# A change to a kernel

A Trainium2 kernel in raw Bass. Each change is traced through the code before it is run; then its result is given, and at the end why.

## The inputs

From the reference program:

~~~python
kernel_name = 'mk_vit_tower_postln_d1_tok_img1024_r4_4dbc27'
~~~

The reference program's inputs, by name, type and shape:

~~~text
x: float32 [8, 3, 256, 256]
L0_tok_scharr: float32 [2, 1, 3, 3]
L0_attn_Wq: float32 [256, 256]
L0_attn_bq: float32 [256]
L0_attn_Wk: float32 [256, 256]
L0_attn_bk: float32 [256]
L0_attn_Wv: float32 [256, 256]
L0_attn_bv: float32 [256]
L0_ffn_Wr: float32 [256, 8]
L0_ffn_W1: float32 [8, 256, 1024]
L0_ffn_W2: float32 [8, 1024, 256]
~~~

## The kernel

This version passes the check below. Parts that the changes do not touch are left out, as marked.

~~~python
from contextlib import ExitStack
import numpy as np
import concourse.bass as bass
from concourse import mybir
P = 128
ALU = mybir.AluOpType
ACT = mybir.ActivationFunctionType
AX_X = mybir.AxisListType.X
F32 = mybir.dt.float32
F32R = mybir.dt.float32r
BF16 = mybir.dt.bfloat16
U32 = mybir.dt.uint32
# ... lines 13 to 31 left out
):
    B, CH, S, D = x.shape
    E, _, F = W1.shape
    DC, SC, FC = D // P, S // P, F // P
    T = B * S
# ... lines 37 to 48 left out
    with ExitStack() as ctx:
# ... lines 50 to 53 left out
        bank = [ctx.enter_context(nc.psum_tensor(f"bank{i}", [P, 512], F32)) for i in range(8)]
# ... lines 55 to 76 left out
        WCOLS = DC * F + FC * D
        PIECE = WCOLS // 4
        w_raw = sb("w_raw", [P, 2, WCOLS])
        w_hi = sb("w_hi", [P, 2, WCOLS], F32R)
        w_lo = sb("w_lo", [P, 2, WCOLS], F32R)
        VCOLS = D + 2
        attn_hi = w_hi[:, 1, :]
        attn_lo = w_lo[:, 1, :]
# ... lines 85 to 90 left out
        xT_hi, xT_lo = halves(0, 2, DC, S)
        yT_hi, yT_lo = halves(2 * DC * S, DC, S)
        wqk_hi, wqk_lo = halves(3 * DC * S, DC, D)
# ... lines 94 to 99 left out
        assert 2 * PIECE + BAND <= WCOLS
        band_hi, band_lo = [t[:, 0, 2 * PIECE:2 * PIECE + BAND].rearrange("p (t f n) -> p t f n", t=TAPS, f=2)
                            for t in (w_hi, w_lo)]
# ... lines 103 to 110 left out
        edges_abs = tokens_mem[:, 0:4 * D].rearrange("p (c f s) -> p c f s", c=DC, f=2)
        xT = sb("xT", [P, 2, DC, S])
# ... lines 113 to 143 left out
        onehots = sb("onehots", [P, B + 1, E], BF16)
# ... lines 145 to 156 left out
        def hidden_halves(n):
            if n >= FC * (E - 1) + 2:
                c = slice((n % FC) * CAP, (n % FC + 1) * CAP)
                return w_hi[:, E % 2, c], w_lo[:, E % 2, c]
# ... lines 161 to 204 left out
        edges_ready = sem("edges_ready")
        xT_ready = sem("xT_ready")
# ... lines 207 to 214 left out
        xT_hi_ready = sem("xT_hi_ready")
        xT_lo_ready = sem("xT_lo_ready")
# ... lines 217 to 220 left out
        scores_done = sem("scores_done")
# ... lines 222 to 242 left out
        w_hi_ready = sem("w_hi_ready")
        w_lo_ready = sem("w_lo_ready")
# ... lines 245 to 259 left out
        AHEAD_CONV, AHEAD_GRAY = 2, 3
        L = B - 1
        SPLIT_AT, SPLIT_EARLY = 4, 2
# ... lines 263 to 265 left out
        def _(sp):
# ... lines 267 to 271 left out
            def load_first(e):
                if e >= 2:
                    sp.wait_ge(w_lo_ready, 4 * (e - 1))
                sp.dma_start(w_raw[:, e % 2, 0:DC * F].rearrange("p (c f) -> p c f", c=DC),
                             W1[e].rearrange("(c p) f -> p c f", p=P)).then_inc(w_in[e % 2], 16)
            def load_second(e):
                sp.dma_start(w_raw[:, e % 2, DC * F:WCOLS].rearrange("p (c d) -> p c d", c=FC),
# ... lines 279 to 300 left out
            for i in range(B + 2):
# ... lines 302 to 308 left out
                if i + AHEAD_GRAY + 2 < B:
                    load_picture(i + AHEAD_GRAY + 2)
            for i in range(TR):
                sp.wait_ge(rows_out[i], 16 * SC * len(range(i, B, TR)))
# ... lines 313 to 322 left out
            for i in range(2):
                sp.wait_ge(lone_out[i], 16 * (B // 2))
                sp.wait_ge(z_out[i], 16 * NS * (E // 2))
        @block.gpsimd
        def _(pool):
            steps = [0]
            def step(ins):
                steps[0] += 1
                ins.then_inc(pool_step, 1)
            def settle():
                pool.wait_ge(pool_step, steps[0])
            def link(ins):
                step(ins)
                settle()
            link(pool.memset(tap_mask[:, :, :], 0.0))
            for dy in range(TAPS):
                pool.affine_select(out=tap_mask[:, dy], in_=tap_mask[:, dy],
                                   compare_op=ALU.not_equal, fill=1.0, base=TAPS - dy,
                                   pattern=[[-1, SPAN]], channel_multiplier=1).then_inc(mask_ready, 1)
            for half in (gray_hi, gray_lo):
                step(pool.memset(half[:, :, :, 0:1].bitcast(F32), 0.0))
                step(pool.memset(half[:, :, :, PAD_COLS - 1:PAD_COLS].bitcast(F32), 0.0))
            settle()
            link(pool.memset(ident[:, :], 0.0))
            pool.affine_select(out=ident[:, :], in_=ident[:, :], compare_op=ALU.not_equal, fill=1.0,
                               base=0, pattern=[[-1, P]], channel_multiplier=1).then_inc(pool_const, 1)
            link(pool.memset(blank[:, :], 0.0))
            pool.memset(blank[:, D + 1:D + 2].bitcast(U32), NOWHERE).then_inc(pool_const, 1)
            step(pool.memset(causal[:, :], 0.0))
            step(pool.memset(tri[:, :], 1.0))
            step(pool.memset(ones[:, :], 1.0))
            step(pool.memset(onehots[:, 0, :], 0.0))
            step(pool.memset(ymv[:, :, :], 1.0))
            settle()
            step(pool.affine_select(out=causal[:, S - P:S], in_=causal[:, S - P:S], compare_op=ALU.is_ge,
                                    fill=MASKED, base=0, pattern=[[-1, P]], channel_multiplier=1))
            step(pool.affine_select(out=tri[:, :], in_=tri[:, :], compare_op=ALU.is_ge, fill=0.0,
                                    base=0, pattern=[[1, P]], channel_multiplier=-1))
            step(pool.iota(rank[:, :, :], pattern=[[0, SC], [-1, E]], base=E, channel_multiplier=0,
                           allow_small_or_imprecise_dtypes=True))
# ... lines 363 to 378 stand in the diff
                    pool.wait_ge(t_ready, SC * (b - 1))
                link(pool.tensor_tensor(rstd[:, b % 2], ve[:, :], minus_half[:, 0:SC], ALU.pow))
                pool.tensor_tensor(nmr[:, b % 2], nmean[:, :], rstd[:, b % 2], ALU.mult).then_inc(rstd_ready, 1)
            def number_rows(b):
                if b >= TR:
                    pool.wait_ge(rows_out[b % TR], 16 * SC * (b // TR))
                step(pool.tensor_copy(trow[:, b % TR, :, D + 1:D + 2].bitcast(U32),
                                      token_id[:, SC * b:SC * b + SC].unsqueeze(2)))
            def scale_lone(b):
                link(pool.tensor_tensor(v2[:, :], rstd[:, b % 2], rstd[:, b % 2], ALU.mult))
                link(pool.tensor_tensor(v2n[:, :], v2[:, :], mv[:, :, 1], ALU.mult))
                link(pool.tensor_scalar(v2e[:, :], v2n[:, :], 1.0, EPS / 4, ALU.mult, ALU.add))
                if b >= 2:
                    pool.wait_ge(lone_ready, b - 1)
                pool.tensor_tensor(lone_scale[:, b % 2], v2e[:, :], minus_half[:, 0:SC], ALU.pow
                                   ).then_inc(lone_scale_ready, 1)
            def exp_bias(b):
                pool.wait_ge(nmax_ready, SC * (b + 1))
                pool.wait_ge(rowc_ready, b + 1)
                if b >= 1:
                    pool.wait_ge(probs_ready, b)
                link(pool.tensor_tensor(nfull[:, :], nmax[:, :], rowc[:, :], ALU.subtract))
                pool.tensor_tensor(nbias[:, :], nfull[:, :], rowc[:, :], ALU.add).then_inc(nbias_ready, 1)
            def scatter(b):
                pool.wait_ge(slot_ready, b + 1)
                pool.wait_ge(factor_ready, b + 1)
                settle()
                if b == 0:
                    pool.wait_ge(blanked, 16 * BLANKS)
                for s in range(SC):
                    pool.indirect_dma_start(
# ... lines 410 to 437 stand in the diff
            scale_lone(L - 1)
            number_rows(L)
            scale_rows(L)
            scale_lone(L)
            scatter(L - 2)
            scatter(L - 1)
            scatter(L)
            def scale_out(e):
                pool.wait_ge(yvar_ready, e + 1)
                if e >= 2:
                    pool.wait_ge(z_ready, e - 1)
                link(pool.tensor_tensor(yrstd[:, e % 2], yve[:, :], minus_half[:, 0:NS], ALU.pow))
                pool.tensor_tensor(ynmr[:, e % 2], ynmean[:, :], yrstd[:, e % 2], ALU.mult).then_inc(yrstd_ready, 1)
            def scatter_tile(e, j):
                n = SLOTS[j][1]
                pool.indirect_dma_start(
                    out_rows, bass.IndirectOffsetOnAxis(ap=ein[0:n, e, j, D + 1:D + 2].bitcast(U32), axis=0),
                    z[0:n, e % 2, j, :], None, bounds_check=T - 1, oob_is_err=False
                ).then_inc(z_out[e % 2], 16)
            def scatter_out(e):
                if e == 0:
                    for i in range(2):
                        pool.wait_ge(lone_out[i], 16 * (B // 2))
                pool.wait_ge(z_ready, e + 1)
                for j in range(NS):
                    scatter_tile(e, j)
            for e in range(E - 1):
                scale_out(e)
                if e < E - 2:
                    scatter_out(e)
            def scale_last(j):
                e, c = E - 1, slice(j, j + 1)
                pool.wait_ge(yvar_ready, E + j)
                link(pool.tensor_tensor(yrstd[:, e % 2, c], yve[:, c], minus_half[:, c], ALU.pow))
                pool.tensor_tensor(ynmr[:, e % 2, c], ynmean[:, c], yrstd[:, e % 2, c], ALU.mult
                                   ).then_inc(yrstd_ready, 1)
            scale_last(0)
            scatter_out(E - 2)
            for j in range(NS):
                if j + 1 < NS:
# ... lines 478 to 481 left out
        def _(act):
# ... lines 483 to 495 left out
            def edges(b):
                if b >= 1:
                    act.wait_ge(xT_ready, b)
                for c in range(DC):
                    act.wait_ge(conv_done, DC * b + c + 1)
                    act.activation(edges_abs[:, c].rearrange("p f s -> p (f s)"), bank[c][:, :], ACT.Abs
                                   ).then_inc(edges_ready, 1)
            def tokens_high(b):
                act.wait_ge(xT_ready, b + 1)
                if b >= 2:
                    act.wait_ge(scores_done, b - 1)
                act.activation(xT_hi[:, b % 2], xT[:, b % 2], ACT.Copy).then_inc(xT_hi_ready, 1)
            def project_keys(b):
                act.wait_ge(y_done, b + 1)
                if b >= 1:
                    act.wait_ge(scores_done, b)
# ... lines 512 to 557 left out
                                         scale=lone_scale[:, b % 2, s:s + 1])
                ins.then_inc(lone_ready, 1)
            def t_t(b):
                act.wait_ge(tT_done, b + 1)
                if b >= 1:
                    act.wait_ge(logits_done, b)
                act.activation(tT[:, :, :].rearrange("p c s -> p (c s)"), bank[2][:, :], ACT.Copy
                               ).then_inc(tT_ready, 1)
            def route_exp(b):
                act.wait_ge(lsub_ready, b + 1)
                act.activation(lexp[:, :, :], lsub[:, :, :], ACT.Exp).then_inc(lexp_ready, 1)
            def split_high(n):
                e, k = divmod(n, 4)
                c = slice(k * PIECE, (k + 1) * PIECE)
                act.wait_ge(w_in[e % 2], 32 * (e // 2 + 1))
                if e >= 2:
                    act.wait_ge(h_used, FC * (e - 1))
                act.activation(w_hi[:, e % 2, c], w_raw[:, e % 2, c], ACT.Copy).then_inc(w_hi_ready, 1)
            act.dma_start(taps[:, :], bass.AP(scharr.tensor, 0, [[0, 1], [1, TAP_COLS]])).then_inc(taps_in, 16)
            act.wait_ge(scaled_ready, 1)
            act.wait_ge(mask_ready, 1)
            for dx in range(TAPS):
                for f in range(2):
                    tap = f * TAPS * TAPS + dx
                    ins = act.activation(band[:, dx, f, :], tap_mask[:, 0], ACT.Copy, scale=half_taps[:, tap:tap + 1])
                ins.then_inc(part_ready, 1)
            act.wait_ge(first_pix, 16)
            act.activation(red[:, 0, 0], pix[:, 0, 0, 0], ACT.Copy, scale=GRAY[0]).then_inc(first_red, 1)
            act.wait_ge(pix_in[0], 16)
            act.activation(red[:, 0, 1], pix[:, 0, 0, 1], ACT.Copy, scale=GRAY[0]).then_inc(red_ready, 1)
            band_high()
            gray_high(0)
            scale_red(1)
            gray_high(1)
            edges(0)
            act.wait_ge(setup_mm, 1)
            for c in range(DC):
                ins = act.activation(wvT_hi[:, c, 0:D], bank[2][:, c * D:(c + 1) * D], ACT.Copy)
            ins.then_inc(wv_hi_ready, 1)
            tokens_high(0)
            scale_red(2)
            gray_high(2)
            edges(1)
            tokens_high(1)
            act.wait_ge(setup_ev, 2)
            for i in range(L):
                if i >= 2:
                    t_t(i - 2)
                if i >= 1:
                    prob_t(i - 1)
                project_keys(i)
                if i >= 1:
                    tokens_high(i + 1)
                if i >= 2:
                    norm_lone(i - 2)
                    route_exp(i - 2)
                if 0 <= i - SPLIT_AT < SPLIT_EARLY:
                    split_high(i - SPLIT_AT)
                if i == 0:
                    scale_red(AHEAD_GRAY)
                elif i + AHEAD_GRAY < B:
                    scale_red(i + AHEAD_GRAY)
                project_values(i)
                row_constant(i)
                if i >= 1:
                    norm_rows(i - 1)
                if i == L - 1:
                    project_keys(L)
                probs(i)
                if i + AHEAD_GRAY < B:
                    gray_high(i + AHEAD_GRAY)
                if i + AHEAD_CONV < B:
                    edges(i + AHEAD_CONV)
            t_t(L - 2)
            project_values(L)
            row_constant(L)
            prob_t(L - 1)
            probs(L)
            prob_t(L)
            norm_lone(L - 2)
            norm_rows(L - 1)
            t_t(L - 1)
            route_exp(L - 2)
            norm_rows(L)
            route_exp(L - 1)
            t_t(L)
            norm_lone(L - 1)
            route_exp(L)
            norm_lone(L)
            for n in range(SPLIT_EARLY, 4):
                split_high(n)
            def ein_t(e):
                if e >= 2:
                    act.wait_ge(h_done, FC * (e - 1))
                for c, b in enumerate((3, 7)):
                    act.wait_ge(einT_done, DC * e + c + 1)
                    act.activation(einT_hi[:, e % 2, c, :], bank[b][:, 0:CAP], ACT.Copy).then_inc(einT_hi_ready, 1)
# ... lines 655 to 669 left out
            def norm_out(e):
# ... lines 671 to 673 left out
                for j, (_, n) in enumerate(SLOTS):
# ... lines 675 to 696 left out
            for j, (_, n) in enumerate(SLOTS):
# ... lines 698 to 702 left out
        def _(dve):
# ... lines 704 to 712 left out
            def make_gray(b):
                dve.wait_ge(red_ready, b + 1)
                link(dve.scalar_tensor_tensor(red[:, b % 2], pix[:, b % 2, 1], GRAY[1], red[:, b % 2],
                                              ALU.mult, ALU.add))
                dve.scalar_tensor_tensor(red[:, b % 2], pix[:, b % 2, 2], GRAY[2], red[:, b % 2],
                                         ALU.mult, ALU.add).then_inc(gray_ready, 1)
            def gray_low(b):
                dve.wait_ge(gray_hi_ready, b + 1)
                dve.tensor_tensor(gray_lo[:, b % 2, :, 1:D + 1], red[:, b % 2],
                                  gray_hi[:, b % 2, :, 1:D + 1].bitcast(F32), ALU.subtract).then_inc(gray_lo_ready, 1)
            def make_band(dx):
                dve.wait_ge(part_ready, dx + 1)
                for dy in range(1, TAPS):
                    for f in range(2):
                        tap = (f * TAPS + dy) * TAPS + dx
                        ins = dve.scalar_tensor_tensor(band[:, dx, f, :], tap_mask[:, dy], half_taps[:, tap:tap + 1],
                                                       band[:, dx, f, :], ALU.mult, ALU.add)
                        if dx < TAPS - 1 or dy < TAPS - 1:
                            step(ins)
                        else:
                            ins.then_inc(band_ready, 1)
                    if dy < TAPS - 1:
                        settle()
            dve.memset(one_row[:, :], 1.0).then_inc(row_ready, 1)
            dve.wait_ge(taps_spread, 1)
            dve.tensor_scalar(half_taps[:, :], bank[4][:, 0:TAP_COLS], 0.5, None, ALU.mult).then_inc(scaled_ready, 1)
            dve.wait_ge(mask_ready, TAPS)
            dve.wait_ge(scaled_ready, 1)
            for dx in range(TAPS):
                make_band(dx)
            dve.wait_ge(pool_const, 1)
            dve.wait_ge(first_red, 1)
            link(dve.scalar_tensor_tensor(red[:, 0, 0], pix[:, 0, 1, 0], GRAY[1], red[:, 0, 0], ALU.mult, ALU.add))
            step(dve.scalar_tensor_tensor(red[:, 0, 0], pix[:, 0, 2, 0], GRAY[2], red[:, 0, 0], ALU.mult, ALU.add))
            dve.wait_ge(red_ready, 1)
            link(dve.scalar_tensor_tensor(red[:, 0, 1], pix[:, 0, 1, 1], GRAY[1], red[:, 0, 1], ALU.mult, ALU.add))
            dve.scalar_tensor_tensor(red[:, 0, 1], pix[:, 0, 2, 1], GRAY[2], red[:, 0, 1],
                                     ALU.mult, ALU.add).then_inc(gray_ready, 1)
            gray_low(0)
            dve.wait_ge(band_hi_ready, 1)
            dve.tensor_tensor(band_lo[:, :, :, :], band[:, :, :, :], band_hi[:, :, :, :].bitcast(F32), ALU.subtract
# ... lines 754 to 759 stand in the diff
                if b == 0 and s == 0:
                    dve.wait_ge(consts_in, 32)
                ins = dve.tensor_tensor(xb[:, b % 2, s, :], bank[2][:, s * D:(s + 1) * D], bvb[:, :], ALU.add)
                step(ins) if s < SC - 1 else ins.then_inc(xb_ready, 1)
            def keys_low(b):
                dve.wait_ge(yT_hi_ready, b + 1)
                for c in range(DC):
                    ins = dve.scalar_tensor_tensor(yT_lo[:, c, :], bank[3][:, c * S:(c + 1) * S],
                                                   key_bias[:, c:c + 1], yT_hi[:, c, :].bitcast(F32),
                                                   ALU.add, ALU.subtract)
                    if c < DC - 1:
                        step(ins)
                ins.then_inc(yT_ready, 1)
            def softmax_max(b):
                dve.wait_ge(scores_done, b + 1)
                if b >= 1:
                    dve.wait_ge(probs_ready, b)
                for s in range(SC):
                    n = (s + 1) * P
                    dve.tensor_tensor_reduce(score[:, s, 0:n], bank[6][:, s * S:s * S + n],
                                             causal[:, S - n:S], -SCALE, -MASKED, ALU.add, ALU.min,
                                             nmax[:, s:s + 1]).then_inc(nmax_ready, 1)
            def softmax_sum(b):
                dve.wait_ge(probs_ready, b + 1)
                step(dve.reciprocal(rinv[:, b % 2, :], psumr[:, b % 2, :]))
            def attend(b):
                dve.wait_ge(attn_done, b + 1)
                settle()
                dve.wait_ge(xb_ready, b + 1)
                if b >= 2:
                    dve.wait_ge(t_ready, SC * (b - 1))
                for s in range(SC):
                    dve.scalar_tensor_tensor(resid[:, b % 2, s, :], bank[5][:, s * D:(s + 1) * D],
                                             rinv[:, b % 2, s:s + 1], xb[:, b % 2, s, :], ALU.mult, ALU.add
                                             ).then_inc(resid_ready, 1)
                for s in range(SC):
                    dve.wait_ge(resid_ready, SC * b + s + 1)
                    step(dve.bn_stats(stats[:, s, :], resid[:, b % 2, s, :]))
                if b >= 1:
                    dve.wait_ge(lone_scale_ready, b)
# ... lines 800 to 804 left out
                dve.tensor_scalar(ve[:, :], mv[:, :, 1], EPS, None, ALU.add).then_inc(var_ready, 1)
            def route(b):
                dve.wait_ge(logits_done, b + 1)
                logits = route_bank(b)[:, LOGITS:LOGITS + SC * E].rearrange("p (s e) -> p s e", e=E)
                link(dve.tensor_reduce(lmax[:, :], logits, AX_X, ALU.max))
                peak = lmax[:, :].unsqueeze(2).broadcast_to([P, SC, E])
                step(dve.tensor_tensor(hit[:, :, :], logits, peak, ALU.is_equal))
                dve.tensor_tensor(lsub[:, :, :], logits, peak, ALU.subtract).then_inc(lsub_ready, 1)
                settle()
                link(dve.tensor_tensor(hrank[:, :, :], hit[:, :, :], rank[:, :, :], ALU.mult))
                link(dve.tensor_reduce(best[:, b % 2], hrank[:, :, :], AX_X, ALU.max))
                dve.tensor_tensor(onehot[:, b % 2], rank[:, :, :],
                                  best[:, b % 2].unsqueeze(2).broadcast_to([P, SC, E]), ALU.is_equal
                                  ).then_inc(onehot_ready, 1)
            def tally(b):
                dve.wait_ge(onehot_ready, b + 1)
                link(dve.tensor_tensor(onehots[:, b + 1, :], onehots[:, b, :], onehot[:, b % 2, 0, :], ALU.add))
                link(dve.tensor_tensor(onehots[:, b + 1, :], onehots[:, b + 1, :], onehot[:, b % 2, 1, :],
                                       ALU.add))
            def factor(b):
                dve.wait_ge(lexp_ready, b + 1)
                link(dve.tensor_reduce(lsum[:, :], lexp[:, :, :], AX_X, ALU.add))
                dve.reciprocal(trow[:, b % TR, :, D], lsum[:, :]).then_inc(factor_ready, 1)
            def assign(b):
                dve.wait_ge(count_done, b + 1)
                dve.wait_ge(onehot_ready, b + 1)
                count = route_bank(b)[:, COUNTS:COUNTS + SC * E].rearrange("p (s e) -> p s e", e=E)
                step(dve.tensor_tensor(mine[:, :, :], onehot[:, b % 2], count, ALU.mult))
                step(dve.tensor_scalar(base[:, :], best[:, b % 2], -float(CAP), float(E * CAP - 1),
                                       ALU.mult, ALU.add))
                settle()
                link(dve.tensor_reduce(place[:, :], mine[:, :, :], AX_X, ALU.add))
                step(dve.tensor_scalar(over[:, :], place[:, :], float(CAP), float(NOWHERE), ALU.is_gt, ALU.mult))
                step(dve.tensor_tensor(basep[:, :], base[:, :], place[:, :], ALU.add))
                settle()
                if b >= TR:
                    dve.wait_ge(rows_out[b % TR], 16 * SC * (b // TR))
                dve.tensor_tensor(slot[:, b % TR, :], basep[:, :], over[:, :], ALU.add).then_inc(slot_ready, 1)
            dve.wait_ge(setup_mm, 2)
            link(dve.tensor_copy(wqk_hi.rearrange("p a b -> p (a b)"), bank[3][:, :]))
            dve.tensor_tensor(wqk_lo.rearrange("p a b -> p (a b)"), bank[3][:, :],
                              wqk_hi.bitcast(F32).rearrange("p a b -> p (a b)"), ALU.subtract
                              ).then_inc(setup_ev, 1)
            dve.wait_ge(wv_hi_ready, 1)
# ... lines 849 to 860 stand in the diff
            step(dve.tensor_copy(key_bias[:, :], bank[4][:, 0:DC]))
            step(dve.tensor_scalar(bias_dot[:, :], bank[4][:, 2 * DC:2 * DC + 1], SCALE, None, ALU.mult))
            settle()
            dve.tensor_tensor(wvT_lo[:, :, D:VCOLS], biases, wvT_hi[:, :, D:VCOLS].bitcast(F32),
                              ALU.subtract).then_inc(setup_ev, 1)
            make_gray(2)
            gray_low(2)
# ... lines 868 to 873 stand in the diff
                    attend(i - 1)
                if i >= 2:
                    factor(i - 2)
                    tally(i - 2)
                residual_in(i, 0)
                residual_in(i, 1)
                softmax_max(i)
                if i == L - 1:
                    keys_low(L)
                if i >= 2:
                    assign(i - 2)
# ... lines 885 to 892 stand in the diff
            attend(L - 1)
            softmax_sum(L)
            attend(L)
            route(L - 2)
            tally(L - 2)
            factor(L - 2)
            route(L - 1)
            tally(L - 1)
            assign(L - 2)
            factor(L - 1)
            assign(L - 1)
# ... lines 904 to 915 stand in the diff
                    ins = dve.tensor_tensor(einT_lo[:, e % 2, c, :], bank[b][:, 0:CAP],
                                            einT_hi[:, e % 2, c, :].bitcast(F32), ALU.subtract)
                    ins.then_inc(einT_ready, 1)
            def hidden(e, j):
                n = FC * e + j
                dve.wait_ge(h_hi_ready, n + 1)
                hi, lo = hidden_halves(n)
                dve.scalar_tensor_tensor(lo, bank[n % 2][:, 0:CAP], 0.0, hi.bitcast(F32), ALU.max, ALU.subtract
                                         ).then_inc(h_ready, 1)
            def expert_out(e):
                if e >= 2:
                    dve.wait_ge(z_ready, e - 1)
                dve.wait_ge(turned, e + 1)
                for j, (_, n) in enumerate(SLOTS):
                    at, o = TURNED[j]
                    dve.scalar_tensor_tensor(y[0:n, e % 2, j, :], bank[at][0:n, o:o + D],
                                             ein[0:n, e, j, D:D + 1], ein[0:n, e, j, 0:D],
                                             ALU.mult, ALU.add).then_inc(y_ready, 1)
            def expert_stats(e):
                for j, (_, n) in enumerate(SLOTS):
                    dve.wait_ge(y_ready, NS * e + j + 1)
                    step(dve.bn_stats(ystats[0:n, j, :], y[0:n, e % 2, j, :]))
            def expert_var(e):
                if e >= 1:
                    dve.wait_ge(yrstd_ready, e)
                settle()
                for j, (_, n) in enumerate(SLOTS):
                    step(dve.bn_aggr(ymv[0:n, j, :], ystats[0:n, j, :]))
                settle()
# ... lines 945 to 951 stand in the diff
            for e in range(E):
                for j in range(FC):
                    hidden(e, j)
                    if e >= 1:
                        if j in (0, 1):
                            split_low(4 * e + 2 + j)
                        if j == 3:
                            expert_out(e - 1)
                        if j == (7 if e < E - 1 else 4):
                            expert_stats(e - 1)
                        if j == (7 if e < E - 1 else 5):
                            expert_var(e - 1)
                    if e + 1 < E:
                        if j in (4, 6):
                            split_low(4 * (e + 1) + (j - 4) // 2)
                        if j == 5:
                            ein_t(e + 1)
            e = E - 1
            dve.wait_ge(yrstd_ready, e)
            for j, (_, n) in enumerate(SLOTS):
                dve.wait_ge(last_done, j + 1)
                dve.scalar_tensor_tensor(y[0:n, e % 2, j, :], bank[LAST_BANKS[j]][0:n, 0:D],
                                         ein[0:n, e, j, D:D + 1], ein[0:n, e, j, 0:D],
                                         ALU.mult, ALU.add).then_inc(y_ready, 1)
                dve.wait_ge(y_ready, NS * e + j + 1)
                link(dve.bn_stats(ystats[0:n, j, :], y[0:n, e % 2, j, :]))
                link(dve.bn_aggr(ymv[0:n, j, :], ystats[0:n, j, :]))
                step(dve.tensor_scalar(ynmean[:, j:j + 1], ymv[:, j, 0:1], -1.0, None, ALU.mult))
                dve.tensor_scalar(yve[:, j:j + 1], ymv[:, j, 1:2], EPS, None, ALU.add).then_inc(yvar_ready, 1)
                settle()
        @block.tensor
        def _(pe):
            def product(to, a, b, first, last):
                (ah, al), (bh, bl) = a, b
                pe.matmul(to, ah, bh, start=first, stop=False)
                pe.matmul(to, ah, bl, start=False, stop=False)
                return pe.matmul(to, al, bh, start=False, stop=last)
            def setup():
                pe.wait_ge(attn_w_in, 16 * 3)
                pe.wait_ge(pool_const, 1)
# ... lines 992 to 1016 left out
            def convolve(b):
                pe.wait_ge(gray_hi_ready, b + 1)
                for c in range(DC):
                    if b >= 1:
                        pe.wait_ge(edges_ready, DC * (b - 1) + c + 1)
# ... lines 1022 to 1034 left out
            def project_keys(b):
                pe.wait_ge(xT_lo_ready, b + 1)
                if b >= 1:
                    pe.wait_ge(rowc_ready, b)
                for c in range(DC):
                    for k in range(DC):
                        w = slice(c * P, (c + 1) * P)
                        ins = product(bank[3][:, c * S:(c + 1) * S], (wqk_hi[:, k, w], wqk_lo[:, k, w]),
                                      (xT_hi[:, b % 2, k, :], xT_lo[:, b % 2, k, :]), k == 0, k == DC - 1)
                ins.then_inc(y_done, 1)
            def tokens_as_rows(b):
                if b >= 2:
                    pe.wait_ge(tT_ready, b - 1)
                for s in range(SC):
                    for c in range(DC):
                        ins = pe.transpose(bank[2][:, s * D + c * P:s * D + (c + 1) * P],
                                           xT[:, b % 2, c, s * P:(s + 1) * P], ident[:, :])
                ins.then_inc(xnat_done, 1)
            def project_values(b):
                pe.wait_ge(yT_ready, b + 1)
                for s, (at, o) in enumerate(((3, 0), (4, VALUES))):
# ... lines 1056 to 1061 left out
                    t = slice(s * P, (s + 1) * P)
                    for k in range(DC):
                        ins = product(bank[at][:, o:o + VCOLS], (xT_hi[:, b % 2, k, t], xT_lo[:, b % 2, k, t]),
                                      (wvT_hi[:, k, :], wvT_lo[:, k, :]), k == 0, k == DC - 1)
                ins.then_inc(v_done, 1)
            def scores(b):
                if b >= 1:
                    pe.wait_ge(nmax_ready, SC * b)
                for s in range(SC):
                    n = (s + 1) * P
                    for k in range(DC):
                        q = slice(s * P, (s + 1) * P)
                        ins = product(bank[6][:, s * S:s * S + n], (yT_hi[:, k, q], yT_lo[:, k, q]),
                                      (xT_hi[:, b % 2, k, 0:n], xT_lo[:, b % 2, k, 0:n]), k == 0, k == DC - 1)
                ins.then_inc(scores_done, 1)
# ... lines 1077 to 1080 left out
                pe.transpose(bank[7][:, 2 * P:3 * P], prob[:, 1, P:2 * P], ident[:, :]).then_inc(pT_done, 1)
            def attend(b):
                pe.wait_ge(probT_ready, b + 1)
                if b >= 1:
                    pe.wait_ge(resid_ready, SC * b)
                pe.matmul(bank[5][:, 0:D], probT[:, 0:P], val[:, b % 2, 0, :], start=True, stop=True)
                pe.matmul(bank[5][:, D:2 * D], probT[:, P:2 * P], val[:, b % 2, 0, :], start=True, stop=False)
                pe.matmul(bank[5][:, D:2 * D], probT[:, 2 * P:3 * P], val[:, b % 2, 1, :], start=False, stop=True
                          ).then_inc(attn_done, 1)
            def turn(b):
                pe.wait_ge(t_ready, SC * (b + 1))
                pe.wait_ge(xb_ready, min(b + 2, B))
                for c in range(DC):
                    for s in range(SC):
                        ins = pe.transpose(bank[2][:, c * S + s * P:c * S + (s + 1) * P],
                                           trow[:, b % TR, s, c * P:(c + 1) * P], ident[:, :])
                ins.then_inc(tT_done, 1)
            def logits(b):
                if b == 0:
                    pe.wait_ge(consts_in, 32)
                pe.wait_ge(tT_ready, b + 1)
                if b >= L - 1:
                    pe.wait_ge(edges_ready, DC * B)
                else:
                    if b >= 1:
                        pe.wait_ge(slot_ready, b)
                    pe.wait_ge(rowc_ready, b + 2 if b < L - 2 else B)
                for s in range(SC):
                    for k in range(DC):
                        o = LOGITS + s * E
                        ins = pe.matmul(route_bank(b)[:, o:o + E], tT[:, k, s * P:(s + 1) * P], wr[:, k, :],
                                        start=(k == 0), stop=(k == DC - 1))
                ins.then_inc(logits_done, 1)
            def count(b):
                pe.wait_ge(onehot_ready, b + 1)
                if b < L - 1:
                    pe.wait_ge(rowc_ready, min(b + 3, B))
                o, acc = COUNTS, route_bank(b)
                pe.matmul(acc[:, o:o + E], ones[:, :], onehots[:, b, :], start=True, stop=False)
                pe.matmul(acc[:, o:o + E], tri[:, :], onehot[:, b % 2, 0, :], start=False, stop=True)
                pe.matmul(acc[:, o + E:o + 2 * E], ones[:, :], onehots[:, b, :], start=True, stop=False)
                pe.matmul(acc[:, o + E:o + 2 * E], ones[:, :], onehot[:, b % 2, 0, :], start=False, stop=False)
                pe.matmul(acc[:, o + E:o + 2 * E], tri[:, :], onehot[:, b % 2, 1, :], start=False, stop=True
                          ).then_inc(count_done, 1)
            pe.wait_ge(row_ready, 1)
            pe.wait_ge(taps_in, 16)
            pe.matmul(bank[4][:, 0:TAP_COLS], one_row[:, :], taps[:, :], start=True, stop=True).then_inc(taps_spread, 1)
            convolve(0)
            setup()
            setup_biases()
            convolve(1)
            pe.wait_ge(setup_ev, 1)
            project_keys(0)
            for i in range(L):
                if i >= 1:
                    prob_t(i - 1)
                if 1 <= i:
                    project_keys(i)
                tokens_as_rows(i)
                if i >= 2:
                    logits(i - 2)
                if i >= 1:
                    attend(i - 1)
                project_values(i)
                scores(i)
                if i >= 2:
                    count(i - 2)
                if i + AHEAD_CONV < B:
                    convolve(i + AHEAD_CONV)
                if i == L - 1:
                    project_keys(L)
                if i >= 1:
                    turn(i - 1)
            project_values(L)
            scores(L)
            prob_t(L - 1)
            tokens_as_rows(L)
            attend(L - 1)
            logits(L - 2)
            prob_t(L)
            attend(L)
            turn(L - 1)
            logits(L - 1)
            count(L - 2)
            turn(L)
            count(L - 1)
            logits(L)
            count(L)
            def ein_t(e):
                pe.wait_ge(ein_in[e], 32)
                if e >= 1:
                    pe.wait_ge(einT_ready, DC * e)
                for c, b in enumerate((3, 7)):
                    for j, (o, n) in enumerate(SLOTS):
                        ins = pe.transpose(bank[b][:, o:o + n], ein[0:n, e, j, c * P:(c + 1) * P],
                                           ident[0:n, 0:n])
                    ins.then_inc(einT_done, 1)
            def hidden(e, j):
                n = FC * e + j
                if j == 0:
                    pe.wait_ge(w_lo_ready, 4 * e + 2)
                if n >= 2:
                    pe.wait_ge(h_ready, n - 1)
                for k in range(DC):
                    if j == 0:
                        pe.wait_ge(einT_ready, DC * e + k + 1)
                    w = slice(k * F + j * P, k * F + (j + 1) * P)
                    ins = product(bank[n % 2][:, 0:CAP], (w_hi[:, e % 2, w], w_lo[:, e % 2, w]),
                                  (einT_hi[:, e % 2, k, :], einT_lo[:, e % 2, k, :]), k == 0, k == DC - 1)
                ins.then_inc(h_done, 1)
            def wait_hidden(e, j):
                pe.wait_ge(h_ready, FC * e + j + 1)
                if j % 4 == 0:
                    pe.wait_ge(w_lo_ready, 4 * e + 3 + j // 4)
            def halves_of_hidden(n, cols):
                return [half[:, cols] for half in hidden_halves(n)]
            def halves_of_second(e, first, end):
                return w_hi[:, e % 2, first:end], w_lo[:, e % 2, first:end]
            def expert_out(e, j):
                n = FC * e + j
                wait_hidden(e, j)
                w = DC * F + j * D
                for c in range(DC):
                    if j == 0 and e >= 1:
                        pe.wait_ge(sum_ready, DC * (e - 1) + c + 1)
                    ins = product(bank[SUM_BANKS[c]][:, 0:CAP], halves_of_second(e, w + c * P, w + (c + 1) * P),
                                  halves_of_hidden(n, slice(0, CAP)), j == 0, j == FC - 1)
                    if j == FC - 1 and c < DC - 1:
                        ins.then_inc(chunk_done, 1)
                ins.then_inc(h_used, 1)
            def turn_out(e):
# ... lines 1212 to 1220 left out
            def last_tile(i, j):
                o, m = SLOTS[i]
                w = DC * F + j * D
                ins = product(bank[LAST_BANKS[i]][0:m, 0:D], halves_of_hidden(FC * (E - 1) + j, slice(o, o + m)),
# ... lines 1225 to 1269 left out
~~~

## The check

Each version is built for the chip and then run in the instruction-level simulator with its race detector on. The run must end, and the outputs must be finite and agree with the reference within bounds. A version can fail by a data race, a semaphore race, a deadlock, NaN or inf, wrong values, a read of memory that it has not written, or a refusal by the build. The simulator fills memory that was never written with NaN and refuses most reads of bytes that still belong to an earlier tile.

## Change 1, to the kernel above

~~~diff
--- before.py
+++ after.py
@@ -363,16 +363,6 @@
             step(pool.iota(token_id[:, :], pattern=[[P, T // P]], base=0, channel_multiplier=1))
             settle()
             pool.memset(minus_half[:, 0:4], -0.5).then_inc(pool_const, 1)
-            def tokens(b):
-                pool.wait_ge(edges_ready, DC * (b + 1))
-                if b >= 2:
-                    pool.wait_ge(scores_done, b - 1)
-                pool.tensor_tensor(xT[:, b % 2], edges_abs[:, :, 0, :], edges_abs[:, :, 1, :], ALU.add
-                                   ).then_inc(xT_ready, 1)
-            def tokens_low(b):
-                pool.wait_ge(xT_hi_ready, b + 1)
-                pool.tensor_tensor(xT_lo[:, b % 2], xT[:, b % 2], xT_hi[:, b % 2].bitcast(F32), ALU.subtract
-                                   ).then_inc(xT_lo_ready, 1)
             def scale_rows(b):
                 pool.wait_ge(var_ready, b + 1)
                 if b >= 2:
@@ -410,28 +400,15 @@
                         dispatched, bass.IndirectOffsetOnAxis(ap=slot[:, b % TR, s:s + 1], axis=0),
                         trow[:, b % TR, s, :], None, bounds_check=E * CAP - 1, oob_is_err=False
                     ).then_inc(rows_out[b % TR], 16)
-            def split_low(n):
-                e, k = divmod(n, 4)
-                c = slice(k * PIECE, (k + 1) * PIECE)
-                pool.wait_ge(w_hi_ready, n + 1)
-                pool.tensor_tensor(w_lo[:, e % 2, c], w_raw[:, e % 2, c], w_hi[:, e % 2, c].bitcast(F32),
-                                   ALU.subtract).then_inc(w_lo_ready, 1)
-            tokens(1)
-            tokens_low(1)
             for i in range(L):
                 if i >= 1:
                     number_rows(i - 1)
-                    tokens_low(i + 1)
                     scale_rows(i - 1)
                 exp_bias(i)
                 if i >= 1:
                     scale_lone(i - 1)
                 if i >= 2:
                     scatter(i - 2)
-                if i + AHEAD_CONV < B:
-                    tokens(i + AHEAD_CONV)
-                if 0 <= i - SPLIT_AT < SPLIT_EARLY:
-                    split_low(i - SPLIT_AT)
             number_rows(L - 1)
             exp_bias(L)
             scale_rows(L - 1)
@@ -754,6 +731,22 @@
                               ).then_inc(band_lo_ready, 1)
             make_gray(1)
             gray_low(1)
+            def tokens(b):
+                dve.wait_ge(edges_ready, DC * (b + 1))
+                if b >= 2:
+                    dve.wait_ge(scores_done, b - 1)
+                dve.tensor_tensor(xT[:, b % 2], edges_abs[:, :, 0, :], edges_abs[:, :, 1, :], ALU.add
+                                  ).then_inc(xT_ready, 1)
+            def tokens_low(b):
+                dve.wait_ge(xT_hi_ready, b + 1)
+                dve.tensor_tensor(xT_lo[:, b % 2], xT[:, b % 2], xT_hi[:, b % 2].bitcast(F32), ALU.subtract
+                                  ).then_inc(xT_lo_ready, 1)
+            def split_low(n):
+                e, k = divmod(n, 4)
+                c = slice(k * PIECE, (k + 1) * PIECE)
+                dve.wait_ge(w_hi_ready, n + 1)
+                dve.tensor_tensor(w_lo[:, e % 2, c], w_raw[:, e % 2, c], w_hi[:, e % 2, c].bitcast(F32),
+                                  ALU.subtract).then_inc(w_lo_ready, 1)
             def residual_in(b, s):
                 if s == 0:
                     dve.wait_ge(xnat_done, b + 1)
@@ -849,12 +842,8 @@
             for c in range(DC):
                 step(dve.tensor_tensor(wvT_lo[:, c, 0:D], bank[2][:, c * D:(c + 1) * D],
                                        wvT_hi[:, c, 0:D].bitcast(F32), ALU.subtract))
-            dve.wait_ge(edges_ready, DC)
-            dve.tensor_tensor(xT[:, 0], edges_abs[:, :, 0, :], edges_abs[:, :, 1, :], ALU.add
-                              ).then_inc(xT_ready, 1)
-            dve.wait_ge(xT_hi_ready, 1)
-            dve.tensor_tensor(xT_lo[:, 0], xT[:, 0], xT_hi[:, 0].bitcast(F32), ALU.subtract
-                              ).then_inc(xT_lo_ready, 1)
+            tokens(0)
+            tokens_low(0)
             dve.wait_ge(setup_mm, 3)
             biases = bank[4][:, DC:2 * DC].unsqueeze(2).broadcast_to([P, DC, VCOLS - D])
             step(dve.tensor_copy(wvT_hi[:, :, D:VCOLS], biases))
@@ -868,6 +857,8 @@
             dve.wait_ge(pool_const, 3)
             for i in range(L):
                 keys_low(i)
+                if i >= 1:
+                    tokens_low(i + 1)
                 if i >= 2:
                     route(i - 2)
                 if i >= 1:
@@ -885,8 +876,15 @@
                 if i + AHEAD_GRAY < B:
                     make_gray(i + AHEAD_GRAY)
                 softmax_sum(i)
+                if i == 0:
+                    tokens(1)
+                    tokens_low(1)
                 if i + AHEAD_GRAY < B:
                     gray_low(i + AHEAD_GRAY)
+                if 0 <= i - SPLIT_AT < SPLIT_EARLY:
+                    split_low(i - SPLIT_AT)
+                if i + AHEAD_CONV < B:
+                    tokens(i + AHEAD_CONV)
             softmax_max(L)
             residual_in(L, 0)
             residual_in(L, 1)
@@ -904,12 +902,6 @@
             route(L)
             factor(L)
             assign(L)
-            def split_low(n):
-                e, k = divmod(n, 4)
-                c = slice(k * PIECE, (k + 1) * PIECE)
-                dve.wait_ge(w_hi_ready, n + 1)
-                dve.tensor_tensor(w_lo[:, e % 2, c], w_raw[:, e % 2, c], w_hi[:, e % 2, c].bitcast(F32),
-                                  ALU.subtract).then_inc(w_lo_ready, 1)
             def ein_t(e):
                 for c, b in enumerate((3, 7)):
                     dve.wait_ge(einT_hi_ready, DC * e + c + 1)
@@ -945,7 +937,6 @@
                 step(dve.tensor_scalar(ynmean[:, :], ymv[:, :, 0], -1.0, None, ALU.mult))
                 settle()
                 dve.tensor_scalar(yve[:, :], ymv[:, :, 1], EPS, None, ALU.add).then_inc(yvar_ready, 1)
-            dve.wait_ge(w_lo_ready, SPLIT_EARLY)
             for n in range(SPLIT_EARLY, 4):
                 split_low(n)
             ein_t(0)
~~~

### Trace

**Step 1. The hunks in order.**
- Pool helpers: `tokens` and `tokens_low` leave gpsimd. They touch `edges_abs`, `xT`, `xT_hi`, `xT_lo`, `edges_ready`, `scores_done`, `xT_ready`, `xT_hi_ready`, `xT_lo_ready`.
- Pool loop: `split_low` leaves (`w_raw`, `w_hi`, `w_lo`, `w_hi_ready`, `w_lo_ready`). The calls `tokens(1)`, `tokens_low(1)`, `tokens_low(i + 1)`, `tokens(i + AHEAD_CONV)` and `split_low(i - SPLIT_AT)` leave too.
- Vector helpers: the same three functions are added under `dve`, before `residual_in`.
- Vector setup: the inline block for picture 0 becomes `tokens(0)`, `tokens_low(0)`.
- Vector loop head: `tokens_low(i + 1)` after `keys_low(i)` for `i >= 1`.
- Vector loop tail: at `i == 0`, `tokens(1)` and `tokens_low(1)` after `softmax_sum(0)`; then `gray_low`, `split_low`, `tokens(i + AHEAD_CONV)`.
- After the loop: the old vector `split_low` definition and `dve.wait_ge(w_lo_ready, SPLIT_EARLY)` go.
- The scalar, tensor and sync blocks have no hunk.

**Step 2. Operand legality of the moved instructions.**
`tokens` adds two SBUF views of `edges_abs` into `xT`. `tokens_low` subtracts `xT_hi[...].bitcast(F32)` from `xT` into `xT_lo`, and `split_low` has the same form. The vector block already ran the picture-0 forms and a `split_low`, and every operand shown is in SBUF starting at partition 0, so the two-input quadrant hazard does not arise. No new name is read. `tokens(0)` expands to `wait_ge(edges_ready, DC)` and the same add; `tokens_low(0)` expands to `wait_ge(xT_hi_ready, 1)` and the same subtract. That hunk changes nothing by value.

**Step 3. Increments of the moved semaphores.**
`xT_ready` gets one per picture: `tokens(0)` in setup, `tokens(1)` at i=0, then `tokens(2)` at i=0, `tokens(3)` at i=1, up to `tokens(B - 1)` at i = B-3. With L = B-1 the loop covers i = 0..B-2, so every picture is served once. `xT_lo_ready` gets pictures 0 and 1, then `tokens_low(2)` at i=1, up to `tokens_low(L)` at i = L-1. Counts are complete, so any trouble lies in position rather than number.

**Step 4. Vector program order up to the first loop trip.**
Setup ends with `make_gray(2)`, `gray_low(2)`, `dve.wait_ge(pool_const, 3)`. Trip i=0 is then: `keys_low(0)`, `residual_in(0, 0)`, `residual_in(0, 1)`, `softmax_max(0)`, `make_gray(3)`, `softmax_sum(0)`, and only then `tokens(1)`. The waits in front of `tokens(1)` are therefore:
- `keys_low(0)`: `dve.wait_ge(yT_hi_ready, b + 1)`, value 1.
- `residual_in(0, 0)`: `xnat_done` 1.
- `softmax_max(0)`: `scores_done` 1.
- `make_gray(3)`: `red_ready` 4.
- `softmax_sum(0)`: `probs_ready` 1.

Before the change, Pool called `tokens(1)` ahead of its loop, with only `edges_ready` 2·DC to meet. Question: does anything need picture 1's tokens before those five waits can be met?

**Step 5. Scalar program order.**
The unchanged scalar block runs `edges(0)`, the `wvT_hi` copies, `tokens_high(0)`, `scale_red(2)`, `gray_high(2)`, `edges(1)`, `tokens_high(1)`, `act.wait_ge(setup_ev, 2)`, then its loop. `tokens_high(1)` begins with `act.wait_ge(xT_ready, b + 1)`, which is `xT_ready >= 2`. `edges(1)` needs only `xT_ready` 1, given by `tokens(0)`, and `conv_done`, from the tensor block's `convolve(1)`, so the scalar queue does get as far as `tokens_high(1)`.

At that moment `xT_ready` is 1. Its second increment can come only from vector `tokens(1)`: the Pool source is removed, and no printed line on another engine increments it.

**Step 6. Can the vector queue reach `tokens(1)` meanwhile?**
`keys_low(0)` waits for `yT_hi_ready` 1. Its increment falls in left-out lines. The printed gpsimd and vector code has no such increment, and the scalar helper `project_keys(b)` starts with `act.wait_ge(y_done, b + 1)` and continues into the lines left out. Its call `project_keys(0)` is inside the scalar loop, after `tokens_high(1)`. If that helper is the source, the cycle closes: scalar `tokens_high(1)` waits for vector `tokens(1)`; vector `tokens(1)` sits behind `keys_low(0)`; `keys_low(0)` waits for scalar `project_keys(0)`, behind `tokens_high(1)`.

**Step 7. Does the cycle rest only on that unseen increment?**
Two further waits point the same way. `make_gray(3)` needs `red_ready` 4. Printed direct increment: one, for picture 0, before the loop. `scale_red(1)` and `scale_red(2)` come before the block; the fourth matches `scale_red(AHEAD_GRAY)`, in scalar loop trip 0. `softmax_sum(0)` needs `probs_ready` 1, matching scalar `probs(0)` in the same trip; that helper must wait on the exp bias, which Pool `exp_bias(0)` computes from `nmax`, itself written by `softmax_max(0)`. No printed Pool or vector line increments `probs_ready`. All three producers would be scalar instructions behind the blocked wait. An engine's own instruction stream stops at its wait; ScalarE and VectorE queues are strict FIFO by the Trainium skill's PSUM page, so nothing later overtakes.

**Step 8. Do the other engines break the cycle?**
Tensor: `project_keys(0)` needs `xT_lo_ready` 1 and can run, giving `y_done` 1. `tokens_as_rows(0)` can run. `project_values(0)` waits `yT_ready` 1, given by `keys_low(0)`, so the tensor queue stops there. Pool: `exp_bias(0)` waits `nmax_ready` SC, from `softmax_max(0)`, so Pool stops. Sync only loads and stores data and does not raise `xT_ready` in its printed lines. Nothing remains that could move.

**Step 9. Does something fail before the stop?**
Up to that point `edges(1)` overwrites `edges_abs` only after `xT_ready` 1, closed by `act.wait_ge(xT_ready, b)`. `tokens_low(0)` reads `xT_hi` after its own `xT_hi_ready` wait. `xT_ready` now comes from one engine, so no mixed increments meet a wait. No earlier fault is seen.

**Step 10. The later places.**
`split_low(0)` and `split_low(1)` at i = 4, 5 follow `w_hi_ready`, which scalar `split_high` raises in the same trips. The removed `dve.wait_ge(w_lo_ready, SPLIT_EARLY)` ordered vector work behind Pool's two pieces; all pieces are now on one engine in order, and the tensor block still waits on `w_lo_ready`. `tokens(2)` at i=0 waits only for `edges_ready` 3·DC, and its `scores_done` 1 protects `xT` slot 0. These look consistent but are not reached.

**Step 11. Weighing.**
The one finding is the cycle between scalar `tokens_high(1)` and vector `keys_low(0)`, present on every schedule because both orders are program order. The remaining doubt is only the left-out lines that raise `yT_hi_ready`, `red_ready` and `probs_ready`; the printed names and call sites all place them behind the blocked scalar wait. The forecast is that the run stops with every compute engine waiting.

Verdict before the run: it deadlocks (chance of passing: 3 in 100).

### Result

The version deadlocked.

~~~text
DeadlockException: Deadlock detected!
simulate(): machine quiescent with 8 timeline(s) still parked — deadlock:
  Core 0: DVE waits for ACT, ACT waits for DVE.
  Core 0: DVE is stuck at I-1373 (TensorScalarPtr, kernel.py:760): yT_hi_ready (Sem156) is 0 and must be >= 1. ACT I-590 (Activation, kernel.py:490) would add 1, but comes 3 instructions after I-586, where ACT is stuck; 7 more instructions would add to it.
  Core 0: ACT is stuck at I-586 (Activation, kernel.py:484): xT_ready (Sem145) is 1 and must be >= 2. DVE I-1389 (TensorTensor, kernel.py:738) would add 1, but comes 12 instructions after I-1373, where DVE is stuck; 6 more instructions would add to it.
  Core 0: PL is stuck at I-181 (EventSemaphore, just before kernel.py:390): nmax_ready (Sem161) is 0 and must be >= 2. DVE I-4351 (ISA, kernel.py:772) would add 1, but comes 6 instructions after I-1373, where DVE is stuck; 15 more instructions would add to it.
  Core 0: PE is stuck at I-2431 (EventSemaphore, just before kernel.py:977): yT_ready (Sem157) is 0 and must be >= 1. DVE I-1374 (TensorScalarPtr, kernel.py:760) would add 1, but comes 1 instruction after I-1373, where DVE is stuck; 7 more instructions would add to it.
  Core 0: SP is stuck at I-72 (DMACopy, kernel.py:270): gray_ready (Sem142) is 3 and must be >= 4. DVE I-1385 (TensorScalarPtr, kernel.py:694) would add 1, but comes 10 instructions after I-1373, where DVE is stuck; 4 more instructions would add to it.
~~~

## Trying a fix

Steps 5 and 6 found this fault. DVE I-1373 in keys_low(0) needs yT_hi_ready 1; ACT I-586 in tokens_high(1) needs xT_ready 2, whose increment, DVE I-1389, comes 12 instructions later. The repair puts tokens(1) and tokens_low(1) ahead of the vector loop.

~~~diff
--- before.py
+++ after.py
@@ -856,4 +856,6 @@
             gray_low(2)
             dve.wait_ge(pool_const, 3)
+            tokens(1)
+            tokens_low(1)
             for i in range(L):
                 keys_low(i)
@@ -877,7 +879,4 @@
                     make_gray(i + AHEAD_GRAY)
                 softmax_sum(i)
-                if i == 0:
-                    tokens(1)
-                    tokens_low(1)
                 if i + AHEAD_GRAY < B:
                     gray_low(i + AHEAD_GRAY)
~~~

Scalar reached keys_low(0)'s producer in the original only after edges(1) and tokens_high(1), so the waits of the moved calls need nothing from the vector loop except tokens(1) itself. Each picture keeps one increment. Later trips need tokens(i + 2) after edges(i + 2), and tokens_low(i + 1) after tokens_high(i + 1); both producers precede any need for later vector work. The remaining risk is a left-out wait or an ordering that Pool's old queue position supplied. Chance of passing: 88 in 100.

The patched version passed the check.

The run confirms that both calls ahead of the vector loop end the deadlock and that no second fault was hidden. It was not run on a chip. The patch cures the cycle and adds no order beyond program order: `keys_low(0)` already stood behind scalar `tokens_high(1)`. All moved work stays on the vector engine; only the place of picture 1's two calls in trip 0 is given up. The forecast's doubt about left-out waits did not come true.

## Why change 1 failed

Scalar `tokens_high(1)` waits for the increment of the vector `tokens(1)`. That call stands behind `keys_low(0)`, whose wait for `yT_hi_ready` can first be met by ACT I-590, which is queued behind `tokens_high(1)`. Neither wait can end; this follows from the code and the message. Before the change Pool ran `tokens(1)` ahead of its own loop, behind only `edges_ready`, so `tokens(1)` needed nothing from the vector loop. A chip would hang too (not run); the Trainium skill's hang page lists unsatisfiable semaphore waits as a cause.

The trace in hindsight. The forecast of a deadlock was right, and steps 5 and 6 decided it.

One false count, step 4, "those five waits": the printed lines put six named waits before `tokens(1)`, since `residual_in(0, 0)` also has `dve.wait_ge(consts_in, 32)`. It does not touch the cycle.

Steps 6 and 7 rested on left-out lines for who raises `yT_hi_ready`, `red_ready` and `probs_ready`. The message settles the first. The other two are not named by it, and step 7's claim about the exp bias stays likely. Step 8's account of Pool and tensor agrees with the message, and the patched version's pass agrees with step 10's view that the later places are consistent.

To carry over. When a producer moves from one engine's queue to another's, list the waits now ahead of it there and check that none is met only by an instruction that, directly or through other engines, has to wait for that producer.
